# A change to a kernel

A Trainium2 kernel in raw Bass. Each change is traced through the code before it is run; then its result is given, and at the end why.

## The inputs

From the reference program:

~~~python
kernel_name = 'mk_prb_d1_jaxref_r2_949864'
_drawn_inputs = setup_inputs
def setup_inputs(seed: int=0):
    np.random.seed(seed)
    _w = jnp.asarray
    def _L0_attn_setup():
        import jax, jax.numpy as jnp
        import numpy as np
        D_MODEL = 512
        NHEAD = 16
        WIN = 128
        key = jax.random.key(seed)
        k0, k1, k2 = jax.random.split(key, 3)
        B, S = (4, 2048)
        x = jax.random.normal(k0, (B, S, D_MODEL), dtype=jnp.float32)
        Wqkv = jax.random.normal(k1, (D_MODEL, 3 * D_MODEL), dtype=jnp.float32) * 0.02
        bqkv = jnp.zeros((3 * D_MODEL,), dtype=jnp.float32)
        Wout = jax.random.normal(k2, (D_MODEL, D_MODEL), dtype=jnp.float32) * 0.02
        bout = jnp.zeros((D_MODEL,), dtype=jnp.float32)
        return {'x': x, 'Wqkv': Wqkv, 'bqkv': bqkv, 'Wout': Wout, 'bout': bout}
    _L0_attn_in = _L0_attn_setup()
    def _L0_ffn_setup():
        import jax, jax.numpy as jnp
        import numpy as np
        def _bitlinear(x, w_latent):
            scale = jax.lax.stop_gradient(jnp.clip(jnp.mean(jnp.abs(w_latent), axis=1, keepdims=True), 1e-05, None))
            tern = jnp.clip(jnp.round(w_latent / scale), -1.0, 1.0)
            w = w_latent + jax.lax.stop_gradient(tern - w_latent)
            return x @ (w * scale).T
        key = jax.random.key(seed)
        ks = jax.random.split(key, 6)
        dim, hidden, rank = (512, 2048, 16)
        B, S = (4, 2048)
        x = jax.random.normal(ks[0], (B, S, dim), dtype=jnp.float32)
        w_fc = 0.02 * jax.random.normal(ks[1], (hidden, dim), dtype=jnp.float32)
        w_proj = 0.02 * jax.random.normal(ks[2], (dim, hidden), dtype=jnp.float32)
        u = 0.02 * jax.random.normal(ks[3], (hidden, rank), dtype=jnp.float32)
        v = 0.02 * jax.random.normal(ks[4], (rank, dim), dtype=jnp.float32)
        fast_b = jax.random.normal(ks[5], (rank, rank), dtype=jnp.float32)
        gate = jnp.float32(0.05)
        return {'x': x, 'fast_b': fast_b, 'w_fc': w_fc, 'w_proj': w_proj, 'u': u, 'v': v, 'gate': gate}
    _L0_ffn_in = _L0_ffn_setup()
    _d = {'L0_attn_x': _L0_attn_in['x'], 'L0_attn_Wqkv': _L0_attn_in['Wqkv'], 'L0_attn_bqkv': _L0_attn_in['bqkv'], 'L0_attn_Wout': _L0_attn_in['Wout'], 'L0_attn_bout': _L0_attn_in['bout'], 'L0_ffn_fast_b': _L0_ffn_in['fast_b'], 'L0_ffn_w_fc': _L0_ffn_in['w_fc'], 'L0_ffn_w_proj': _L0_ffn_in['w_proj'], 'L0_ffn_u': _L0_ffn_in['u'], 'L0_ffn_v': _L0_ffn_in['v'], 'L0_ffn_gate': _L0_ffn_in['gate']}
    _x0 = _d['L0_attn_x']
    _d['L0_attn_x'] = jax.random.normal(jax.random.fold_in(jax.random.key(seed), 1), (1, 8192, 512), dtype=_x0.dtype)
    del _x0
    return _d
def setup_inputs(seed=0):
    import zlib
    import numpy as np
    out = dict(_drawn_inputs(seed))
    spreads = {'L0_attn_bqkv': (0.0, 0.8), 'L0_attn_bout': (0.0, 2.0)}
    factors = {'L0_attn_Wqkv': 30.347,
     'L0_ffn_fast_b': 8.0,
     'L0_ffn_u': 8.0,
     'L0_ffn_v': 8.0,
     'L0_attn_Wout': 6.109}
    for name, (base, spread) in spreads.items():
        noise = np.random.default_rng([zlib.crc32(name.encode()), seed]).standard_normal(out[name].shape)
        drawn = base * np.exp(spread * noise) if base else spread * noise
        out[name] = jnp.asarray(drawn.astype(out[name].dtype))
    for name, factor in factors.items():
        out[name] = (out[name] * factor).astype(out[name].dtype)
    return out
~~~

## The kernel

This version passes the check below. Parts that the changes do not touch are left out, as marked.

~~~python
from contextlib import ExitStack
from dataclasses import dataclass
import concourse.bass as bass
from concourse import mybir
F32 = mybir.dt.float32
F32R = mybir.dt.float32r
BF16 = mybir.dt.bfloat16
F16 = mybir.dt.float16
ALU = mybir.AluOpType
ACT = mybir.ActivationFunctionType
AX_X = mybir.AxisListType.X
P = 128
D = 512
DC = D // P
H = 16
DH = D // H
HC = P // DH
EPS = 1e-5
MIN_SCALE = 1e-5
NEG = -1e30
SCORE_SCALE = 1.0 / float(D) ** 0.5
# ... lines 22 to 33 left out
def identity_on_pool(pool, nc, ident, zeroed, ready):
    nc.gpsimd.memset(ident[:, :], 0.0).then_inc(zeroed, 1)
    pool.wait_ge(zeroed, 1)
    nc.gpsimd.affine_select(out=ident[:, :], in_=ident[:, :], compare_op=ALU.not_equal, fill=1.0,
                            base=0, pattern=[[-1, P]], channel_multiplier=1).then_inc(ready, 1)
# ... lines 39 to 41 left out
def prepare_feed_forward(nc, x, x_in, x_here, fast_b, w_fc, w_proj, u, v, gate, ident, fc_T, proj_T, fc_scale2, proj_scale,
# ... lines 43 to 45 left out
    R = v.shape[0]
    COLS = F // D
    UNITS = FB + DC * COLS
    BUFS = 8
    with ExitStack() as ctx:
        def sb(name, shape, dt=F32):
            return ctx.enter_context(nc.sbuf_tensor(name, shape, dt))
        def sem(name):
            return ctx.enter_context(nc.semaphore(name))
# ... lines 55 to 58 left out
        scale = sb("scale", [P, FB + DC])
# ... lines 60 to 85 left out
        def _(sp):
# ... lines 87 to 96 left out
        def _(pool):
# ... lines 98 to 106 left out
        def _(dve):
            def rows(n):
# ... lines 109 to 160 left out
            for n in range(FB // 4):
                dve.wait_ge(u_copied, n + 1)
                cols = slice(n * D, (n + 1) * D)
# ... lines 164 to 168 left out
        def _(pe):
            pe.wait_ge(ident_done, 1)
            for n in range(UNITS):
                if n < FB:
                    blk, first, src = n, 0, fc_in[:, n % BUFS, :]
                else:
                    blk, first = FB + (n - FB) // COLS, (n - FB) % COLS * D
# ... lines 176 to 204 left out
        def _(act):
# ... lines 206 to 221 left out
            for n in range(UNITS):
# ... lines 223 to 232 left out
                nc.scalar.activation(dst, turn_ps[:, n % 4, :].rearrange("p (k t) -> p k t", k=4), ACT.Sign,
                                     bias=neg_round[:, 0:1], scale=1.0).then_inc(copied, 1)
# ... lines 235 to 242 left out
def feed_forward_stage(nc, x, fast_b, w_fc, w_proj, u, v, gate, xT_dram, partial, weights):
    F = w_fc.shape[0]
    FB = F // P
    NB = D // P
    T = NB * P
# ... lines 248 to 250 left out
    with ExitStack() as ctx:
        def sb(name, shape, dt=F32):
            return ctx.enter_context(nc.sbuf_tensor(name, shape, dt))
        def sem(name):
            return ctx.enter_context(nc.semaphore(name))
        ident = sb("f_ident", [P, P])
# ... lines 257 to 313 left out
        def _(sp):
            def load_x(i):
                for b in range(NB):
                    wait(sp, xn_done, NB * (i - 1) + b + 1)
                    settle(sp, ticks)
                    sp.dma_start(x_in[:, b, :], block_rows(x, NB * i + b)).then_inc(x_here[b], 16)
            for b in range(NB):
                sp.sem_inc(stored[b], 16)
            def store_xT(i, par):
                for b in range(NB):
                    sp.wait_ge(xT_done, NB * i + b + 1)
# ... lines 325 to 329 left out
            def tile(i, par):
                if not is_last(i):
                    load_x(i + 1)
                if not (isinstance(i, int) and i == 0):
                    for b in range(NB):
                        sp.wait_ge(y_done, NB * (i - 1) + b + 1)
                        settle(sp, ticks)
                        sp.dma_start(block_rows(partial, NB * (i - 1) + b), y[:, b, :]).then_inc(stored[b], 16)
                for b in range(NB):
                    sp.dma_start(part_in[:, b, :], block_rows(x, NB * i + b)).then_inc(part_here[b], 16)
# ... lines 340 to 344 left out
            for b in range(NB):
                sp.wait_ge(y_done, NB * (NT - 1) + b + 1)
                sp.dma_start(block_rows(partial, NB * (NT - 1) + b), y[:, b, :]).then_inc(stored[b], 16)
            for b in range(NB):
                sp.wait_ge(stored[b], 16 * (NT + 1))
                sp.wait_ge(xT_stored[b], 32 * NT)
        @block.gpsimd
        def _(pool):
# ... lines 353 to 356 left out
            def tile(i, par):
# ... lines 358 to 360 left out
                for b in range(NB):
                    pool.wait_ge(down_taken, NB * i + b + 1)
                    pool.wait_ge(part_here[b], 16 * (i + 1))
                    nc.gpsimd.tensor_tensor(y[:, b, :], y[:, b, :], part_in[:, b, :], ALU.add).then_inc(y_done, 1)
            tiles(pool, tile)
        @block.scalar
        def _(act):
            def normalise(i, b):
                act.wait_ge(ln_step[b], 5 * i + 5)
                wait(act, x_turned, NB * i + b - 1)
                nc.scalar.activation(xn[:, b % 2, :], x_in[:, b, :], ACT.Identity, bias=stats[:, b, 3:4],
                                     scale=stats[:, b, 2:3]).then_inc(xn_done, 1)
# ... lines 373 to 377 left out
            def low_high(i, par):
                act.wait_ge(low_filled, i + 1)
                nc.scalar.copy(low[:, par, :], low_ps[:, :]).then_inc(low_hi_done, 1)
# ... lines 381 to 386 left out
            def square_hi(i, s):
# ... lines 388 to 390 left out
                nc.scalar.copy(sq_hi[:, s % 2, :], sq[:, s % 2, :]).then_inc(sq_hi_done, 1)
            def tile(i, par):
                for s in range(FB):
# ... lines 394 to 396 left out
                    nc.scalar.activation(relu[:, s % 2, :], up_ps[:, s % 2, :], ACT.Relu,
                                         scale=fc_scale2[:, s:s + 1]).then_inc(relu_done, 1)
# ... lines 399 to 412 left out
        def _(dve):
            def layernorm(i, b, stage):
# ... lines 415 to 425 left out
                else:
                    nc.vector.scalar_tensor_tensor(stats[:, b, 3:4], stats[:, b, 0:1], -1.0, stats[:, b, 2:3],
                                                   ALU.mult, ALU.mult).then_inc(ln_step[b], 1)
            def xT_low(i, par, b):
                dve.wait_ge(xT_hi_done, NB * i + b + 1)
                cols = slice(b * P, (b + 1) * P)
                nc.vector.tensor_tensor(xT_lo[:, par, :, cols], turn_bank(i, b).rearrange("p (c t) -> p c t", c=DC),
                                        xT_hi[:, par, :, cols].bitcast(F32), ALU.subtract).then_inc(xT_done, 1)
            def low_low(i, par):
                dve.wait_ge(low_hi_done, i + 1)
                rows = slice(DH, 2 * DH)
                nc.vector.tensor_tensor(low[rows, par, :], low_ps[rows, :], low[rows, par, :].bitcast(F32),
                                        ALU.subtract).then_inc(low_done, 1)
# ... lines 439 to 444 left out
            def square_lo(i, s):
                dve.wait_ge(sq_hi_done, FB * i + s + 1)
                nc.vector.tensor_tensor(sq_lo[:, s % 2, :], sq[:, s % 2, :], sq_hi[:, s % 2, :].bitcast(F32),
                                        ALU.subtract).then_inc(sq_lo_done, 1)
# ... lines 449 to 455 left out
            def tile(i, par):
                for s in range(FB):
# ... lines 458 to 460 left out
                    nc.vector.scalar_tensor_tensor(sq[:, s % 2, :], up_ps[:, s % 2, :], 0.0, relu[:, s % 2, :],
                                                   ALU.max, ALU.mult).then_inc(sq_done, 1)
# ... lines 463 to 482 left out
        def _(pe):
# ... lines 484 to 492 left out
            def low_rank(i, par):
                pe.wait_ge(xT_done, NB * (i + 1))
                wait(pe, low_done, i)
                for n in range(2 * DC):
                    k, pass_ = divmod(n, 2)
# ... lines 498 to 501 left out
            def up(i, par, s):
                n = FB * i + s
                cols = slice(s * P, (s + 1) * P)
# ... lines 505 to 541 left out
            for s in range(FB - LAG, FB):
                down(NT - 1, s)
def attention_stage(nc, loaded, xT_dram, partial, out):
    NBLK = partial.shape[0] // P
# ... lines 546 to 553 stand in the diff
            return ctx.enter_context(nc.sbuf_tensor(name, shape, dt))
        def sem(name):
            return ctx.enter_context(nc.semaphore(name))
        wqkv_raw, wout_raw, v_bias, qk_bias, bout_wide = loaded.tables
        wqkv_here, wout_here, biases_here = loaded.arrived
        wqkv_hi = sb("wqkv_hi", [P, DC, 3 * D], F32R)
        wqkv_lo = sb("wqkv_lo", [P, DC, 3 * D], F32R)
        wout_hi = sb("wout_hi", [P, DC, D], F32R)
# ... lines 562 to 583 stand in the diff
        pT_ps = ctx.enter_context(nc.psum_tensor("pT_ps", [P, 2, D], F32))
        job_ps = ctx.enter_context(nc.psum_tensor("job_ps", [P, 2, D], F32))
        w_hi_done, w_lo_done = sem("w_hi_done"), sem("w_lo_done")
        wout_hi_done, wout_lo_done = sem("wout_hi_done"), sem("wout_lo_done")
        wide_done, bias_summed, bias_added = sem("v_bias_wide_done"), sem("bias_summed"), sem("bias_added")
# ... lines 589 to 598 stand in the diff
        rcp_done = sem("rcp_done")
        normalised, last_head_normalised = sem("normalised"), sem("last_head_normalised")
        turned = sem("turned")
        pT_done = sem("pT_done")
        pv_done = sem("pv_done")
        oT_hi_done, oT_done = sem("oT_hi_done"), sem("oT_done")
        out_added, y_done = sem("out_added"), sem("y_done")
# ... lines 606 to 609 left out
        def where(t):
            return divmod(t, DC)
        def at(i, b):
            return b if i % XR else 1 - b
# ... lines 614 to 618 left out
            if i % XR:
                return xT[:, k, x_slot(i) - 1:x_slot(i) + 1, :]
            return xT[:, k, 0:2 * XR:2 * XR - 1, :]
        def keys_start(i):
# ... lines 623 to 634 stand in the diff
            i, c = where(t)
            if c == 3:
                return ("v", i + 1, 0) if 0 <= i < NT - 1 else None
            if c == 0:
                return ("v", i, 1) if 2 * i + 2 < NBLK else None
            return ("out", i - 1, c - 1) if 1 <= i <= NT else None
        def a_bank(t):
            return 3 * t % 2
        def pv_bank(t):
            return (3 * (t + 1) + 1) % 2
        def b_bank(t):
            return (3 * t + 2) % 2
# ... lines 647 to 653 stand in the diff
            if b is None:
                return None
            return (v_done, 2 * b[1] + b[2] + 2) if b[0] == "v" else (out_added, 2 * b[1] + b[2] + 1)
        def wait_job_bank(pe, n):
            n -= 2
            while n >= 0 and job_release(n) is None:
                n -= 2
            if n >= 0:
                pe.wait_ge(*job_release(n))
# ... lines 663 to 669 stand in the diff
            for s in range(t + 1):
                if job_a(s) is not None and (s < t or kind == "b"):
                    n += 1
                if job_b(s) is not None and s < t:
                    n += 1
            return n + 1
        A_NUMBER = [job_number(t, "a") for t in range(STEPS + 4)]
        B_NUMBER = [job_number(t, "b") for t in range(STEPS + 4)]
        @block.sync
        def _(sp):
            def load_x(j):
                if j >= XR - 1:
                    sp.wait_ge(job_filled, A_NUMBER[4 * (j - XR) + 5])
                for hl, xT in enumerate((xT_hi, xT_lo)):
                    for r in range(1 if j < 0 else 0, 2):
                        blk = (2 * j + 1 + r) % NBLK
                        sp.dma_start(xT[:, :, x_slot(j) + r, :].bitcast(F32), xT_rows(xT_dram, blk, hl)).then_inc(
                            x_here[j % XR], 16)
            def load_part(i, b):
                if i > 0:
                    sp.wait_ge(out_added, 2 * (i - 1) + b + 1)
                sp.dma_start(part_in[:, b, :], block_rows(partial, 2 * i + b)).then_inc(part_here[b], 16)
# ... lines 692 to 703 stand in the diff
                        if i < NT:
# ... lines 705 to 738 stand in the diff
            for u in range(2):
                copy_keys(u)
            for t in range(STEPS + 3):
                b = job_b(t - 1)
                if b and b[0] == "out":
                    add_bias(b[1], b[2])
                if t < STEPS:
                    normalise_last_head(t, 0)
                if job_a(t) is not None and where(job_a(t))[0] % 2 == 0:
                    copy_keys(job_a(t))
                if t < STEPS:
                    normalise_last_head(t, 1)
            add_bias(NT - 1, 1)
        @block.scalar
# ... lines 753 to 794 stand in the diff
                nc.scalar.copy(wqkv_hi[:, :, cols], wqkv_raw[:, :, cols]).then_inc(w_hi_done, 1)
            act.wait_ge(wout_here, 16)
            nc.scalar.copy(wout_hi[:, :, :], wout_raw[:, :, :]).then_inc(wout_hi_done, 1)
# ... lines 798 to 809 stand in the diff
                if b and b[0] == "v":
                    take_v(b[1], b[2], B_NUMBER[t - 1], b_bank(t - 1))
                for h in range(HC):
                    if 1 <= t <= STEPS:
                        copy_pT(t - 1, 1, h)
# ... lines 815 to 821 stand in the diff
                    if h == 0 and 1 <= t <= STEPS:
                        oT_high(t - 1)
                    if t < STEPS:
                        copy_pT(t, 0, h)
        @block.vector
# ... lines 827 to 844 stand in the diff
                    dve.wait_ge(exped, 8 * t + first + 2)
                    nc.vector.reciprocal(sum_rcp[:, heads], prob_sum[:, heads]).then_inc(rcp_done, 1)
# ... lines 847 to 871 stand in the diff
                if i > 0:
                    dve.wait_ge(y_stored[b], 16 * i)
                nc.vector.tensor_tensor(y[:, b, :], job_ps[:, bank, :], part_in[:, b, :], ALU.add).then_inc(out_added, 1)
            dve.wait_ge(biases_here, 48)
            nc.vector.tensor_copy(v_bias_wide[:, :, :], v_bias[:, :].unsqueeze(2).to_broadcast([P, DC, P])
                                  ).then_inc(wide_done, 1)
            for n, part in enumerate(SPLIT_ORDER):
                cols = slice(part * D, (part + 1) * D)
                dve.wait_ge(w_hi_done, n + 1)
                nc.vector.tensor_tensor(wqkv_lo[:, :, cols], wqkv_raw[:, :, cols],
# ... lines 882 to 896 stand in the diff
                    add_out(b[1], b[2], B_NUMBER[t - 1], b_bank(t - 1))
                if t < STEPS:
# ... lines 899 to 905 stand in the diff
                    oT_low(t - 1)
                if t < STEPS:
                    normalise(t, 1)
            add_out(NT - 1, 1, B_NUMBER[STEPS + 2], b_bank(STEPS + 2))
        @block.tensor
        def _(pe):
            PASSES = 3
            def pass_of(n):
                k, pass_ = divmod(n, PASSES)
                return k, pass_ == 1, pass_ == 2
            def project_qk(u, bank, first, last_):
# ... lines 917 to 927 left out
            def project_v(i, r, bank, first, last_):
                for n in range(first, last_):
# ... lines 930 to 932 left out
                    last = nc.tensor.matmul(job_ps[:, bank, :], a[:, k, x_slot(i) + r, :], w[:, k, 2 * D:3 * D],
                                            start=(n == 0), stop=(n == PASSES * DC - 1))
                return last
            def project_out(i, b, bank, first, last_):
                for n in range(first, last_):
# ... lines 938 to 944 stand in the diff
            def run_a(t, part):
                u = job_a(t)
                if u is None:
                    return
                i, c = where(u)
                if part == 0:
# ... lines 951 to 953 left out
                each = 2 * PASSES * DC // QUARTERS
                last = project_qk(u, a_bank(t), part * each, (part + 1) * each)
                if part == QUARTERS - 1:
                    last.then_inc(job_filled, 1)
            def run_b(t, part):
# ... lines 959 to 962 left out
                if part == 0:
                    wait_job_bank(pe, 3 * t + 2)
                    if kind == "out" and r == 0:
                        pe.wait_ge(oT_done, 4 * i + 4)
                    if kind == "out" and i == 0 and r == 0:
                        pe.wait_ge(wout_lo_done, 1)
                each = PASSES * DC // QUARTERS
                last = (project_v if kind == "v" else project_out)(i, r, b_bank(t), part * each, (part + 1) * each)
                if part == QUARTERS - 1:
                    last.then_inc(job_filled, 1)
# ... lines 973 to 999 stand in the diff
                    pe.wait_ge(pT_done, n - 1)
                if h == HC - 1:
# ... lines 1002 to 1034 stand in the diff
            for k in range(DC):
                for g in range(HC):
                    strip = slice(g * DH, (g + 1) * DH)
                    last = nc.tensor.matmul(score_ps[strip, 0, :], v_bias_wide[:, k, strip], wout_raw[:, k, :],
                                            start=(k == 0), stop=(k == DC - 1), tile_position=(0, g * DH))
# ... lines 1040 to 1042 left out
            for c in range(DC):
                for n in range(PASSES * DC):
# ... lines 1045 to 1047 left out
                    last = nc.tensor.matmul(job_ps[:, 0, c * P:(c + 1) * P], w[:, k, D + c * P:D + (c + 1) * P],
                                            a[:, k, x_slot(-1) + 1, :], start=(n == 0), stop=(n == PASSES * DC - 1))
            last.then_inc(job_filled, 1)
            pe.wait_ge(w_lo_done, 2)
            project_v(-1, 1, 1, 0, PASSES * DC).then_inc(job_filled, 1)
            pe.wait_ge(k0_done, 1)
            pe.wait_ge(w_lo_done, 3)
            pe.wait_ge(x_here[0], 64)
# ... lines 1056 to 1062 stand in the diff
            for t in range(STEPS + 3):
                if t < STEPS:
                    scores(t, 0)
                for part in range(QUARTERS):
                    if 1 <= t <= STEPS:
                        turn_probs(t - 1, 1, part)
                    run_a(t, part)
                if t < STEPS:
                    scores(t, 1)
                if 1 <= t <= STEPS:
# ... lines 1073 to 1079 left out
class AttentionWeights:
# ... lines 1081 to 1084 left out
    def load(self, sp):
        nc = self.nc
        Wqkv, bqkv, Wout, bout = self.sources
        wqkv, wout, v_bias, qk_bias, bout_wide = self.tables
        wqkv_here, wout_here, biases_here = self.arrived
        for k in range(DC):
            sp.dma_start(wqkv[:, k, :], Wqkv[k * P:(k + 1) * P, :]).then_inc(wqkv_here, 16)
        sp.dma_start(wout[:, :, :], Wout.rearrange("(c p) n -> p c n", p=P)).then_inc(wout_here, 16)
        with nc.allow_non_contiguous_dma("a bias vector, once"):
            sp.dma_start(v_bias[:, :], bqkv[2 * D:3 * D].rearrange("(c p) -> p c", p=P)).then_inc(biases_here, 16)
            sp.dma_start(qk_bias[:, :], bqkv[0:2 * D].rearrange("(c p) -> p c", p=P)).then_inc(biases_here, 16)
        sp.dma_start(bout_wide[:, :], bout.partition_broadcast(P)).then_inc(biases_here, 16)
def attention(nc, x, Wqkv, bqkv, Wout, bout, partial):
    HELD["attention"] = (Wqkv, bqkv, Wout, bout)
def feed_forward(nc, x, partial, fast_b, w_fc, w_proj, u, v, gate, out):
    xT_dram = nc.dram_tensor("xT", [2 * x.shape[0], x.shape[1]], F32, kind="Internal").ap()
    with ExitStack() as ctx:
        def sb(name, shape, dt=F32):
            return ctx.enter_context(nc.sbuf_tensor(name, shape, dt))
        def sem(name):
            return ctx.enter_context(nc.semaphore(name))
        weights = AttentionWeights(nc, HELD["attention"],
                                   (sb("wqkv_raw", [P, DC, 3 * D]), sb("wout_raw", [P, DC, D]),
                                    sb("v_bias", [P, DC]), sb("qk_bias", [P, 2 * DC]), sb("bout_wide", [P, D])),
# ... lines 1109 to 1113 left out
def build(nc, x, Wqkv, bqkv, Wout, bout, fast_b, w_fc, w_proj, u, v, gate, out):
    rows = x.rearrange("b s d -> (b s) d")
    partial = nc.dram_tensor("partial", rows.shape, F32, kind="Internal").ap()
    attention(nc, rows, Wqkv, bqkv, Wout, bout, partial)
    feed_forward(nc, rows, partial, fast_b, w_fc, w_proj, u, v, gate, out.rearrange("b s d -> (b s) d"))
def kernel(**inputs):
# ... lines 1120 to 1125 left out
    for name in _INS:
# ... lines 1127 to 1130 left out
        args.append(nc.dram_tensor(f"in_{name}", a.shape, mb.dt.from_np(a.dtype), kind="ExternalInput").ap())
    shape = inputs["L0_attn_x"].shape
    args.append(nc.dram_tensor("out", shape, F32, kind="ExternalOutput").ap())
# ... lines 1134 to 1136 left out
~~~

## The check

Each version is built for the chip and then run in the instruction-level simulator with its race detector on. The run must end, and the outputs must be finite and agree with the reference within bounds. A version can fail by a data race, a semaphore race, a deadlock, NaN or inf, wrong values, a read of memory that it has not written, or a refusal by the build. The simulator fills memory that was never written with NaN and refuses most reads of bytes that still belong to an earlier tile.

## Change 1, to the kernel above

~~~diff
--- before.py
+++ after.py
@@ -546,8 +546,12 @@
     NT = NBLK // 2
     T = 2 * P
     STEPS = DC * NT
-    VR = 6
+    VR = 5
     XR = 3
+    HALF = P // 2
+    KEYS = 2 * P + HALF
+    OR = 6
+    FAR = -NEG * SCORE_SCALE
     ctx = ExitStack()
     with ctx:
         def sb(name, shape, dt):
@@ -562,22 +566,21 @@
         wout_lo = sb("wout_lo", [P, DC, D], F32R)
         v_bias_wide = sb("v_bias_wide", [P, DC, P], F32)
         out_bias = sb("out_bias", [P, D], F32)
-        mask = sb("mask", [P, 3 * P], F32)
+        mask = sb("mask", [P, KEYS], F32)
         ident = sb("ident", [P, P], F32)
         xT_hi = sb("xT_hi", [P, DC, 2 * XR, P], F32R)
         xT_lo = sb("xT_lo", [P, DC, 2 * XR, P], F32R)
-        q_hi = sb("q_hi", [P, DC, 2, P], F32R)
-        q_lo = sb("q_lo", [P, DC, 2, P], F32R)
-        k_hi = sb("k_hi", [P, DC, 6, P], F32R)
-        k_lo = sb("k_lo", [P, DC, 6, P], F32R)
+        queries = sb("queries", [P, DC, 2, P], F32)
+        keys = sb("keys", [P, DC, 6, P], F32)
         values = sb("values", [P, VR, D], F32)
-        probs = wqkv_raw[:, 0:2, :].rearrange("p a (u k) -> p (a u) k", k=3 * P)
+        half_on = sb("values_half_on", [P, VR, D], F32)
+        probs = wqkv_raw.rearrange("p a n -> p (a n)")[:, 0:2 * HC * KEYS].rearrange("p (u k) -> p u k", k=KEYS)
         neg_max = sb("neg_max", [P, 2 * HC], F32)
         prob_sum = sb("prob_sum", [P, 2 * HC], F32)
         sum_rcp = sb("sum_rcp", [P, 2 * HC], F32)
         pT = wqkv_raw[:, 2:4, :].rearrange("p a (h w k) -> p (a h) w k", w=6, k=P)
-        oT_hi = sb("oT_hi", [P, 2, DC, T], F32R)
-        oT_lo = sb("oT_lo", [P, 2, DC, T], F32R)
+        oT_hi = sb("oT_hi", [P, OR, T], F32R)
+        oT_lo = sb("oT_lo", [P, OR, T], F32R)
         part_in = wout_raw[:, 0:2, :]
         y = wout_raw[:, 2:4, :]
         score_ps = ctx.enter_context(nc.psum_tensor("score_ps", [P, HC, D], F32))
@@ -589,10 +592,12 @@
         zeroed, ident_done, mask_done = sem("ident_zeroed"), sem("ident_done"), sem("mask_done")
         x_here = [sem(f"xT_here{r}") for r in range(XR)]
         job_filled = sem("job_filled")
-        k0_hi, k0_done = sem("k0_hi"), sem("k0_done")
-        qk_hi_done, qk_done = sem("qk_hi_done"), sem("qk_done")
+        k0_done = sem("k0_done")
+        q_done, k_done = sem("q_done"), sem("k_done")
         keys_copied = sem("keys_copied")
         v_done = sem("v_done")
+        edge_zeroed = sem("edge_zeroed")
+        v_moved = sem("v_moved")
         scored = sem("scored")
         maxed = sem("maxed")
         exped = sem("exped")
@@ -623,12 +628,14 @@
             return 0 if i % 2 else 2
         def new_keys_at(i):
             return keys_start(i) + 2
-        def window(i, b):
-            first, last = max(2 * i - 1 + b, 0), min(2 * i + 1 + b, NBLK - 1)
-            base = 2 * i - 1 + b
-            return slice((first - base) * P, (last - base + 1) * P)
-        def blocks_seen(i, b):
-            return range(0 if 2 * i - 1 + b >= 0 else 1, 3 if 2 * i + 1 + b < NBLK else 2)
+        def half_rows(s):
+            return slice(s * HALF, (s + 1) * HALF)
+        def first_key(i, b, s):
+            return max(0, -((2 * i - 1 + b) * P + s * HALF))
+        def last_key(i, b, s):
+            return min(KEYS, (NBLK - (2 * i - 1 + b)) * P - s * HALF)
+        def at_edge(i, b):
+            return 2 * i + b == 0 or 2 * i + b == NBLK - 1
         def job_a(t):
             return t + 2 if t + 2 < STEPS else None
         def job_b(t):
@@ -647,7 +654,7 @@
         def job_release(n):
             t, k = divmod(n, 3)
             if k == 0:
-                return (qk_done, job_a(t) + 1) if job_a(t) is not None else None
+                return (k_done, job_a(t) + 1) if job_a(t) is not None else None
             if k == 1:
                 return (oT_done, t) if 1 <= t <= STEPS else None
             b = job_b(t)
@@ -663,7 +670,7 @@
             elif n % 2 == 0:
                 pe.wait_ge(v_done, 2)
             else:
-                pe.wait_ge(qk_done, 2)
+                pe.wait_ge(k_done, 2)
         FIRST_JOBS = 5
         def job_number(t, kind):
             n = FIRST_JOBS
@@ -692,12 +699,23 @@
             def store_y(i, b):
                 sp.wait_ge(y_done, 2 * i + b + 1)
                 sp.dma_start(block_rows(out, 2 * i + b), y[:, b, :]).then_inc(y_stored[b], 16)
+            def move_values(m):
+                sp.wait_ge(v_done, m + 1)
+                if m >= VR:
+                    sp.wait_ge(pv_done, 4 * ((m - VR + 1) // 2) + 4)
+                sp.dma_start(half_on[HALF:P, (m - 1) % VR, :], values[0:HALF, m % VR, :]).then_inc(v_moved, 16)
+                sp.dma_start(half_on[0:HALF, m % VR, :], values[HALF:P, m % VR, :]).then_inc(v_moved, 16)
             for j in range(-1, XR - 1):
                 load_x(j)
             sp.wait_ge(wout_lo_done, 1)
             for b in range(2):
                 load_part(0, b)
+            sp.wait_ge(edge_zeroed, 1)
+            move_values(0)
+            move_values(1)
             for i in range(NT + 1):
+                if 2 * i + 2 < NBLK:
+                    move_values(2 * i + 2)
                 if 1 <= i:
                     for b in range(2):
                         store_y(i - 1, b)
@@ -705,34 +723,38 @@
                             load_part(i, b)
                 if i + XR - 1 < NT:
                     load_x(i + XR - 1)
+                if 2 * i + 3 < NBLK:
+                    move_values(2 * i + 3)
             for b in range(2):
                 sp.wait_ge(y_stored[b], 16 * NT)
         @block.gpsimd
         def _(pool):
             identity_on_pool(pool, nc, ident, zeroed, ident_done)
             nc.gpsimd.memset(mask[:, :], 0.0).then_inc(zeroed, 1)
+            nc.gpsimd.memset(half_on[0:HALF, (-1) % VR, :], 0.0).then_inc(edge_zeroed, 1)
             pool.wait_ge(zeroed, 2)
-            nc.gpsimd.affine_select(out=mask[:, 0:P], in_=mask[:, 0:P], compare_op=ALU.is_ge, fill=NEG,
-                                    base=0, pattern=[[1, P]], channel_multiplier=-1).then_inc(mask_done, 1)
-            nc.gpsimd.affine_select(out=mask[:, 2 * P:3 * P], in_=mask[:, 2 * P:3 * P], compare_op=ALU.is_ge,
-                                    fill=NEG, base=0, pattern=[[-1, P]], channel_multiplier=1).then_inc(mask_done, 1)
+            for s in range(2):
+                rows = half_rows(s)
+                nc.gpsimd.affine_select(out=mask[rows, 0:HALF], in_=mask[rows, 0:HALF], compare_op=ALU.is_ge, fill=NEG,
+                                        base=0, pattern=[[1, HALF]], channel_multiplier=-1).then_inc(mask_done, 1)
+                nc.gpsimd.affine_select(out=mask[rows, 2 * P:KEYS], in_=mask[rows, 2 * P:KEYS], compare_op=ALU.is_ge,
+                                        fill=NEG, base=0, pattern=[[-1, HALF]], channel_multiplier=1
+                                        ).then_inc(mask_done, 1)
+            pool.wait_ge(mask_done, 4)
             pool.wait_ge(bias_summed, 1)
             pool.wait_ge(wout_hi_done, 1)
             nc.gpsimd.tensor_tensor(wout_lo[:, :, :], wout_raw[:, :, :], wout_hi[:, :, :].bitcast(F32),
                                     ALU.subtract).then_inc(wout_lo_done, 1)
             pool.wait_ge(bias_added, 1)
             def normalise_last_head(t, b):
-                i, _ = where(t)
-                cols = window(i, b)
                 u = b * HC + HC - 1
                 pool.wait_ge(rcp_done, 2 * (2 * t + b) + 2)
-                nc.gpsimd.tensor_scalar(probs[:, u, cols], probs[:, u, cols], sum_rcp[:, u:u + 1], None, ALU.mult
+                nc.gpsimd.tensor_scalar(probs[:, u, :], probs[:, u, :], sum_rcp[:, u:u + 1], None, ALU.mult
                                         ).then_inc(last_head_normalised, 1)
             def copy_keys(u):
                 i, c = where(u)
-                pool.wait_ge(qk_done, u + 1)
-                nc.gpsimd.tensor_copy(k_hi[:, c, 0:2, :], k_hi[:, c, 4:6, :])
-                nc.gpsimd.tensor_copy(k_lo[:, c, 0:2, :], k_lo[:, c, 4:6, :]).then_inc(keys_copied, 1)
+                pool.wait_ge(k_done, u + 1)
+                nc.gpsimd.tensor_copy(keys[:, c, 0:2, :], keys[:, c, 4:6, :]).then_inc(keys_copied, 1)
             def add_bias(i, b):
                 pool.wait_ge(out_added, 2 * i + b + 1)
                 nc.gpsimd.tensor_tensor(y[:, b, :], y[:, b, :], out_bias[:, :], ALU.add).then_inc(y_done, 1)
@@ -753,42 +775,37 @@
         def _(act):
             def take_v(i, r, number, bank):
                 act.wait_ge(job_filled, number)
-                if i >= 2:
-                    act.wait_ge(pv_done, 4 * i - 4)
+                m = 2 * i + 1 + r
+                if m >= VR:
+                    act.wait_ge(pv_done, 4 * ((m - VR + 1) // 2) + 4)
+                    act.wait_ge(v_moved, 32 * (m - VR + 1))
                 nc.scalar.copy(values[:, (2 * i + 1 + r) % VR, :], job_ps[:, bank, :]).then_inc(v_done, 1)
             def exp(t, b, h):
-                i, _ = where(t)
-                cols = window(i, b)
                 u = b * HC + h
                 act.wait_ge(maxed, 8 * t + u + 1)
-                nc.scalar.activation(probs[:, u, cols], probs[:, u, cols], ACT.Exp, bias=neg_max[:, u:u + 1], scale=-1.0,
+                nc.scalar.activation(probs[:, u, :], probs[:, u, :], ACT.Exp, bias=neg_max[:, u:u + 1], scale=-1.0,
                                      accum_out=prob_sum[:, u:u + 1]).then_inc(exped, 1)
             def copy_pT(t, b, h):
                 i, _ = where(t)
-                seen = blocks_seen(i, b)
-                first = 3 * at(i, b)
+                first, count = 3 * at(i, b), 2 + h % 2
                 act.wait_ge(turned, 8 * t + b * HC + h + 1)
                 if t >= 1:
                     act.wait_ge(pv_done, t)
-                nc.scalar.copy(pT[:, h, first + seen.start:first + seen.stop, :].rearrange("p w t -> p (w t)"),
-                               pT_ps[:, h % 2, seen.start * P:seen.stop * P]).then_inc(pT_done, 1)
+                nc.scalar.copy(pT[:, h, first:first + count, :].rearrange("p w t -> p (w t)"),
+                               pT_ps[:, h % 2, 0:count * P]).then_inc(pT_done, 1)
             def oT_high(t):
                 i, c = where(t)
                 act.wait_ge(pv_done, t + 1)
-                if i >= 2 and c == 0:
-                    act.wait_ge(job_filled, B_NUMBER[4 * (i - 1) + 2])
-                nc.scalar.copy(oT_hi[:, i % 2, c, :], job_ps[:, pv_bank(t), 0:T]).then_inc(oT_hi_done, 1)
-            def qk_high(u, number, bank):
+                if i >= 1 and c == OR - DC:
+                    act.wait_ge(job_filled, B_NUMBER[4 * i + 2])
+                nc.scalar.copy(oT_hi[:, t % OR, :], job_ps[:, pv_bank(t), 0:T]).then_inc(oT_hi_done, 1)
+            def take_q(u, number, bank):
                 i, c = where(u)
                 act.wait_ge(job_filled, number)
                 if u >= DC:
                     act.wait_ge(scored, 2 * (u - DC) + 2)
-                nc.scalar.activation(q_hi[:, c, :, :].rearrange("p b t -> p (b t)"), job_ps[:, bank, 0:T], ACT.Identity,
-                                     bias=qk_bias[:, c:c + 1], scale=1.0)
-                half = new_keys_at(i)
-                nc.scalar.activation(k_hi[:, c, half:half + 2, :].rearrange("p b t -> p (b t)"),
-                                     job_ps[:, bank, T:2 * T], ACT.Identity,
-                                     bias=qk_bias[:, DC + c:DC + c + 1], scale=1.0).then_inc(qk_hi_done, 1)
+                nc.scalar.activation(queries[:, c, :, :].rearrange("p b t -> p (b t)"), job_ps[:, bank, 0:T],
+                                     ACT.Identity, bias=qk_bias[:, c:c + 1], scale=1.0).then_inc(q_done, 1)
             act.wait_ge(wqkv_here, 64)
             for part in SPLIT_ORDER:
                 cols = slice(part * D, (part + 1) * D)
@@ -798,12 +815,12 @@
             act.wait_ge(biases_here, 48)
             act.wait_ge(job_filled, 1)
             for c in range(DC):
-                last = nc.scalar.activation(k_hi[:, c, keys_start(0) + 1, :], job_ps[:, 0, c * P:(c + 1) * P], ACT.Identity,
+                last = nc.scalar.activation(keys[:, c, keys_start(0) + 1, :], job_ps[:, 0, c * P:(c + 1) * P], ACT.Identity,
                                             bias=qk_bias[:, DC + c:DC + c + 1], scale=1.0)
-            last.then_inc(k0_hi, 1)
+            last.then_inc(k0_done, 1)
             take_v(-1, 1, 2, 1)
             for u in range(2):
-                qk_high(u, 3 + u, u)
+                take_q(u, 3 + u, u)
             take_v(0, 0, 5, 0)
             for t in range(STEPS + 3):
                 b = job_b(t - 1)
@@ -815,7 +832,7 @@
                     if t < STEPS:
                         exp(t, 0, h)
                 if job_a(t) is not None:
-                    qk_high(job_a(t), A_NUMBER[t], a_bank(t))
+                    take_q(job_a(t), A_NUMBER[t], a_bank(t))
                 for h in range(HC):
                     if t < STEPS:
                         exp(t, 1, h)
@@ -827,18 +844,26 @@
         def _(dve):
             def find_max(t, b):
                 i, _ = where(t)
-                cols = window(i, b)
                 dve.wait_ge(scored, 2 * t + b + 1)
                 if t >= 1:
                     dve.wait_ge(turned, 8 * (t - 1) + HC * (b + 1))
                 for h in range(HC):
                     u = b * HC + h
-                    nc.vector.tensor_tensor_reduce(out=probs[:, u, cols], in0=score_ps[:, h, cols], in1=mask[:, cols],
-                                                   scale=-SCORE_SCALE, scalar=3e38, op0=ALU.add, op1=ALU.min,
-                                                   accum_out=neg_max[:, u:u + 1]).then_inc(maxed, 1)
+                    if not at_edge(i, b):
+                        nc.vector.tensor_tensor_reduce(out=probs[:, u, :], in0=score_ps[:, h, 0:KEYS], in1=mask[:, :],
+                                                       scale=-SCORE_SCALE, scalar=3e38, op0=ALU.add, op1=ALU.min,
+                                                       accum_out=neg_max[:, u:u + 1]).then_inc(maxed, 1)
+                        continue
+                    for s in range(2):
+                        rows, first, last = half_rows(s), first_key(i, b, s), last_key(i, b, s)
+                        outside = slice(0, first) if first else slice(last, KEYS)
+                        nc.vector.memset(probs[rows, u, outside], FAR)
+                        done = nc.vector.tensor_tensor_reduce(out=probs[rows, u, first:last],
+                                                              in0=score_ps[rows, h, first:last], in1=mask[rows, first:last],
+                                                              scale=-SCORE_SCALE, scalar=3e38, op0=ALU.add, op1=ALU.min,
+                                                              accum_out=neg_max[rows, u:u + 1])
+                    done.then_inc(maxed, 1)
             def normalise(t, b):
-                i, _ = where(t)
-                cols = window(i, b)
                 for pair in range(2):
                     first = b * HC + 2 * pair
                     heads = slice(first, first + 2)
@@ -847,25 +872,20 @@
                     dve.wait_ge(rcp_done, 2 * (2 * t + b) + pair + 1)
                     for u in range(first, first + 2):
                         if u % HC < HC - 1:
-                            nc.vector.tensor_scalar(probs[:, u, cols], probs[:, u, cols], sum_rcp[:, u:u + 1], None,
+                            nc.vector.tensor_scalar(probs[:, u, :], probs[:, u, :], sum_rcp[:, u:u + 1], None,
                                                     ALU.mult).then_inc(normalised, 1)
             def oT_low(t):
                 i, c = where(t)
                 dve.wait_ge(oT_hi_done, t + 1)
-                nc.vector.tensor_tensor(oT_lo[:, i % 2, c, :], job_ps[:, pv_bank(t), 0:T],
-                                        oT_hi[:, i % 2, c, :].bitcast(F32), ALU.subtract).then_inc(oT_done, 1)
-            def qk_low(u, bank):
+                nc.vector.tensor_tensor(oT_lo[:, t % OR, :], job_ps[:, pv_bank(t), 0:T],
+                                        oT_hi[:, t % OR, :].bitcast(F32), ALU.subtract).then_inc(oT_done, 1)
+            def take_k(u, bank):
                 i, c = where(u)
                 half = new_keys_at(i)
-                dve.wait_ge(qk_hi_done, u + 1)
-                nc.vector.scalar_tensor_tensor(q_lo[:, c, :, :].rearrange("p b t -> p (b t)"), job_ps[:, bank, 0:T],
-                                               qk_bias[:, c:c + 1],
-                                               q_hi[:, c, :, :].rearrange("p b t -> p (b t)").bitcast(F32),
-                                               ALU.add, ALU.subtract)
-                nc.vector.scalar_tensor_tensor(k_lo[:, c, half:half + 2, :].rearrange("p b t -> p (b t)"),
-                                               job_ps[:, bank, T:2 * T], qk_bias[:, DC + c:DC + c + 1],
-                                               k_hi[:, c, half:half + 2, :].rearrange("p b t -> p (b t)").bitcast(F32),
-                                               ALU.add, ALU.subtract).then_inc(qk_done, 1)
+                dve.wait_ge(q_done, u + 1)
+                nc.vector.tensor_scalar(keys[:, c, half:half + 2, :].rearrange("p b t -> p (b t)"),
+                                        job_ps[:, bank, T:2 * T], qk_bias[:, DC + c:DC + c + 1], None, ALU.add
+                                        ).then_inc(k_done, 1)
             def add_out(i, b, number, bank):
                 dve.wait_ge(job_filled, number)
                 dve.wait_ge(part_here[b], 16 * (i + 1))
@@ -882,15 +902,9 @@
                                         wqkv_hi[:, :, cols].bitcast(F32), ALU.subtract).then_inc(w_lo_done, 1)
             dve.wait_ge(bias_summed, 1)
             nc.vector.tensor_tensor(out_bias[:, :], score_ps[:, 0, :], bout_wide[:, :], ALU.add).then_inc(bias_added, 1)
-            dve.wait_ge(mask_done, 2)
-            dve.wait_ge(k0_hi, 1)
-            for c in range(DC):
-                last = nc.vector.scalar_tensor_tensor(k_lo[:, c, keys_start(0) + 1, :], job_ps[:, 0, c * P:(c + 1) * P],
-                                                      qk_bias[:, DC + c:DC + c + 1],
-                                                      k_hi[:, c, keys_start(0) + 1, :].bitcast(F32), ALU.add, ALU.subtract)
-            last.then_inc(k0_done, 1)
+            dve.wait_ge(mask_done, 4)
             for u in range(2):
-                qk_low(u, u)
+                take_k(u, u)
             for t in range(STEPS + 3):
                 b = job_b(t - 1)
                 if b and b[0] == "out":
@@ -899,7 +913,7 @@
                     find_max(t, 0)
                     normalise(t, 0)
                 if job_a(t) is not None:
-                    qk_low(job_a(t), a_bank(t))
+                    take_k(job_a(t), a_bank(t))
                 if t < STEPS:
                     find_max(t, 1)
                 if 1 <= t <= STEPS:
@@ -938,7 +952,7 @@
                     k, o_low, w_low = pass_of(n)
                     w = wout_lo if w_low else wout_hi
                     a = oT_lo if o_low else oT_hi
-                    last = nc.tensor.matmul(job_ps[:, bank, :], a[:, i % 2, k, at(i, b) * P:(at(i, b) + 1) * P],
+                    last = nc.tensor.matmul(job_ps[:, bank, :], a[:, (DC * i + k) % OR, at(i, b) * P:(at(i, b) + 1) * P],
                                             w[:, k, :], start=(n == 0), stop=(n == PASSES * DC - 1))
                 return last
             QUARTERS = 4
@@ -973,27 +987,23 @@
             def scores(t, b):
                 i, c = where(t)
                 if b == 0:
-                    pe.wait_ge(qk_done, t + 1)
+                    pe.wait_ge(k_done, t + 1)
                 if t or b:
                     pe.wait_ge(maxed, 8 * t + HC * b)
                 if b == 0 and i % 2:
                     pe.wait_ge(keys_copied, DC * (i // 2) + c + 1)
-                place = at(i, b)
-                cols = window(i, b)
-                seen = blocks_seen(i, b)
-                first = keys_start(i) + b
-                for pass_ in range(PASSES):
-                    q = q_lo if pass_ == 1 else q_hi
-                    keys = k_lo if pass_ == 2 else k_hi
-                    for h in range(HC):
-                        rows = slice(h * DH, (h + 1) * DH)
-                        last = nc.tensor.matmul(score_ps[:, h, cols], q[rows, c, place, :],
-                                                keys[rows, c, first + seen.start:first + seen.stop, :],
-                                                start=(pass_ == 0), stop=(pass_ == PASSES - 1),
-                                                tile_position=(h * DH, 0))
+                for h in range(HC):
+                    rows = slice(h * DH, (h + 1) * DH)
+                    window = keys[rows, c, :, :].rearrange("p a t -> p (a t)")
+                    for s in range(2):
+                        start = (keys_start(i) + b) * P + s * HALF
+                        first, last_ = first_key(i, b, s), last_key(i, b, s)
+                        last = nc.tensor.matmul(score_ps[half_rows(s), h, first:last_],
+                                                queries[rows, c, at(i, b), half_rows(s)],
+                                                window[:, start + first:start + last_],
+                                                start=True, stop=True, tile_position=(h * DH, s * HALF))
                 last.then_inc(scored, 1)
             def turn_probs(t, b, h):
-                i, _ = where(t)
                 u = b * HC + h
                 n = 8 * t + u
                 if n >= 2:
@@ -1002,33 +1012,51 @@
                     pe.wait_ge(last_head_normalised, 2 * t + b + 1)
                 else:
                     pe.wait_ge(normalised, (HC - 1) * (2 * t + b) + h + 1)
-                for w in blocks_seen(i, b):
-                    last = nc.tensor.transpose(pT_ps[:, h % 2, w * P:(w + 1) * P], probs[:, u, w * P:(w + 1) * P],
+                for w in range(2):
+                    start = w * P + h % 2 * HALF
+                    last = nc.tensor.transpose(pT_ps[:, h % 2, w * P:(w + 1) * P], probs[:, u, start:start + P],
                                                ident[:, :])
+                if h % 2:
+                    both = probs[:, u - 1:u + 1, :].rearrange("p u k -> p (u k)")[:, 2 * P:3 * P]
+                    last = nc.tensor.transpose(pT_ps[:, 1, 2 * P:3 * P], both, ident[:, :])
                 last.then_inc(turned, 1)
             def probs_times_values(t):
                 i, c = where(t)
                 bank = pv_bank(t)
                 wait_job_bank(pe, 3 * (t + 1) + 1)
                 if c == 0:
-                    pe.wait_ge(v_done, min(2 * i + 3, NBLK))
+                    pe.wait_ge(v_moved, 32 * min(2 * i + 3, NBLK))
                 pe.wait_ge(pT_done, 8 * t + 2 * HC)
-                parts = []
-                for blk in (2 * i, 2 * i + 1):
-                    first, second = (3 * place + blk - (2 * i - 1 + at(i, place)) for place in range(2))
-                    parts.append((blk, slice(0, 2), slice(first, second + 1, second - first)))
-                for b, blk in enumerate((2 * i - 1, 2 * i + 2)):
-                    if 0 <= blk < NBLK:
-                        place = at(i, b)
-                        seen = 3 * place + 2 * b
-                        parts.append((blk, slice(place, place + 1), slice(seen, seen + 1)))
-                for n, (blk, places, seen) in enumerate(parts):
-                    for h in range(HC):
-                        head = c * HC + h
-                        strip = slice(h * DH, (h + 1) * DH)
-                        last = nc.tensor.matmul(job_ps[strip, bank, places.start * P:places.stop * P],
-                                                values[:, blk % VR, head * DH:(head + 1) * DH], pT[:, h, seen, :],
-                                                start=(n == 0), stop=(n == len(parts) - 1), tile_position=(0, h * DH))
+                for s in range(2):
+                    for part in range(5):
+                        for h in range(HC):
+                            head = c * HC + h
+                            strip = slice(h * DH, (h + 1) * DH)
+                            odd = h % 2
+                            v = half_on if s != odd else values
+                            base = 2 * i - 1 + (s if odd else 0)
+                            rows, row = slice(0, P), 0
+                            if part == 0:
+                                blk, places = base + 1, slice(0, 2)
+                                first, second = (3 * place + 1 - at(i, place) for place in range(2))
+                                seen = slice(first, second + 1, second - first)
+                            elif part < 3:
+                                b = part - 1
+                                blk, place = base + 2 * b, at(i, b)
+                                places, seen = slice(place, place + 1), slice(3 * place + b, 3 * place + b + 1)
+                                if blk < 0 and not odd and s == 0:
+                                    continue
+                            else:
+                                b = part - 3 if odd else 4 - part
+                                if 2 * i + b == (0 if odd else NBLK - 1):
+                                    continue
+                                place, rows, row = at(i, b), half_rows(odd), odd * HALF
+                                blk = base + b + (-1 if odd else 2)
+                                places, seen = slice(place, place + 1), slice(3 * place + 2, 3 * place + 3)
+                            out_ = job_ps[strip, bank, 0:T].rearrange("p (a t) -> p a t", t=P)[:, places, half_rows(s)]
+                            last = nc.tensor.matmul(out_, v[rows, blk % VR, head * DH:(head + 1) * DH],
+                                                    pT[rows, h | 1 if part > 2 else h, seen, half_rows(s)],
+                                                    start=(part == 0), stop=(part == 4), tile_position=(row, h * DH))
                 last.then_inc(pv_done, 1)
             pe.wait_ge(wide_done, 1)
             pe.wait_ge(wout_here, 16)
@@ -1056,7 +1084,7 @@
             project_qk(0, 0, 0, 2 * PASSES * DC).then_inc(job_filled, 1)
             pe.wait_ge(v_done, 1)
             project_qk(1, 1, 0, 2 * PASSES * DC).then_inc(job_filled, 1)
-            pe.wait_ge(qk_done, 1)
+            pe.wait_ge(k_done, 1)
             project_v(0, 0, 0, 0, PASSES * DC).then_inc(job_filled, 1)
             pe.wait_ge(bias_added, 1)
             pe.wait_ge(ident_done, 1)
~~~

### Trace

1. Hunks in order.
- Constants: `VR` 6 to 5, new `HALF`=64, `KEYS`=320, `OR`=6, `FAR`.
- Buffers: `mask` [P,320]; `queries` and `keys` replace hi/lo pairs; `half_on` is new; `probs` is re-viewed over `wqkv_raw`; `oT_*` becomes a ring of 6.
- Semaphores: `q_done`, `k_done`, `edge_zeroed`, `v_moved`; `k0_done` moves to ScalarE.
- Helpers: `first_key`, `last_key`, `at_edge`.
- SP: `move_values`. Pool: four mask selects, a memset of `half_on`, one key copy.
- ScalarE: `take_v`, `exp`, `copy_pT`, `oT_high`, `take_q`. VectorE: `find_max`, `normalise`, `oT_low`, `take_k`.
- TensorE: `project_out`, `scores`, `turn_probs`, `probs_times_values`.

2. Sizes. NBLK=64, NT=32, STEPS=128. Per partition, q pair 8192 to 4096 B, k pair 24576 to 12288, values 12288 to 10240, oT pair 16384 to 12288, mask 1536 to 1280, `half_on` +10240. The total falls. `probs` takes elements 0 to 2559 of 6144; `pT` begins at 3072, so they are disjoint.

3. Mask. Query r of a half and key column j differ by j-128-r, so the window needs r <= j <= r+256. Columns 0:64 keep j-r>=0; columns 256:320 keep r-j'>=0. Both halves get both selects, 4 increments, and VectorE waits `mask_done, 4`. This takes the select's channel index as counted from the slice's first partition.

4. Keys and scores. For even i the largest window is (2+1)*128+64=448, ending at 768, the exact width. At i=0,b=0: s=0 starts at 256 with first 128, so column 384, slot 3; s=1 starts at 320 with first 64, again 384. Slot 3 is written by ScalarE under `k0_done`, which PE awaits. At i=31,b=1, last_key is 256 and 192, so block 64 is never touched.

5. Does `take_k(u)` overwrite keys in use? It waits `q_done, u+1`; ScalarE first waits `scored, 2*(u-DC)+2`. For u=8 (slots 4,5) that is scored 10, tile 1, whose `scores` waited `keys_copied`, so Pool's read is finished too. For u=4 (slots 2,3), scored 2 covers tile 0. `copy_keys(8)` waits k_done 9, after scored 10. The queries follow the same chain, and the PSUM bank passes ScalarE, then VectorE, then PE by `k_done`. No overlap survives.

6. Score matmuls. Head h uses row tile 32h and bank h, halves at partitions 0 and 64. The Trainium skill's PSUM page says `first_mm` clears only the written quadrants of the bank, so s=1 leaves s=0 intact. Only one row tile writes each bank. Output is 320 columns, under 512.

7. Edge columns. `find_max` memsets columns 0:128 or 0:64 at block 0, and 256:320 or 192:320 at block 63, then reduces exactly the written score columns. Exp(-FAR+neg_max) gives 0. One `maxed` per head remains, so 8 per step as the waits count. Memset and reduce write disjoint bytes, on VectorE's FIFO queue.

8. Transposes. Even heads take columns 0:256, odd heads 64:320. The third transpose flattens two heads and takes 256:384: even columns 256:320 land in rows 0:64, odd columns 0:64 in rows 64:128. Odd `copy_pT` copies three blocks, even two, and PV reads the tail with `h | 1`. Before the odd transpose, its even neighbour's `normalised` wait has already been passed; `find_max` awaits all four `turned`.

9. PV indices. i=1 (at = b): part 0 uses seen 1,3; i=2 (at = 1-b): seen 0,4; both give w=1-b. Even tail s=0 is block 2i+1+b, rows 0:64; odd tail s=0 is shifted block 2i-2+b, rows 64:128; odd s=1 is block 2i-1+b, rows 64:128. All match the keys. Part 0 covers both places and starts; part 4 is never skipped (even: 2i=63 impossible; odd: 2i+1=0 impossible). The s=1 start clears bits, not the finished s=0 data.

10. Could an uninitialised half be multiplied by zero probability? At i=0 shifted block -1 is slot 4: rows 0:64 are memset, rows 64:128 come from move 0. At i=31, block 64 reads `values` slot 4, block 59, and shifted 63's upper rows hold move 59's data. Finite times zero stays zero.

11. Is row tiling safe in PV? Part 3 and 4 use rows 0:64 for even and 64:128 for odd heads in one bank, but different strips, hence different quadrants; each strip keeps its own 64-row tile. The skill measured errors for row tiles in the same bank and quadrant, though it quotes a vendor warning at bank level. The shown per-quadrant behaviour leaves no same-quadrant pair of disjoint row tiles.

12. Ring reuse with VR=5. Block n of `values`, lower shifted n and upper shifted n-1 are last read by tile (n+1)//2; with n=m-5 this is the awaited `4*((m-VR+1)//2)+4`. But `move_values(4)` overwrites the zeroed slot-4 half with no such wait. Is tile 0 done? It needs v_done 5, produced by ScalarE's step 5; in step 4 ScalarE ran `oT_high(3)`, which waits `pv_done, 4`. That line orders it.

13. `v_moved` is shared by several DMAs; can a later move fill a count? PE waits 96 at pv(0); move 3 needs v_done 4, from a v job PE fills in step 3, after pv(0). In the middle, i=15 waits 1056 and move 33 needs the job of step 63, after pv(60). At i=31 it waits 2048, all 64 moves. ScalarE's `v_moved, 32*(m-VR+1)` follows its pv_done wait: for m=7, pv_done 8 implies PE already saw 160, needing 96; for m=63, 1952 against 1888. Counts cannot be borrowed.

14. Deadlock. Move 2i+2 needs v_done 2i+3 (ScalarE step 4i+1) and pv_done 4i (PE step 4i), both before pv(4i) of step 4i+1. It precedes `store_y(i-1)`, whose jobs are at 4i+1 and 4i+2. Move 2i+3 needs step 4i+4, before anything the next SP iteration must supply. The SP order advances.

15. oT ring. t=4i+2 replaces tile i-1's first slot and waits `B_NUMBER[4i+2]`, the second out job of tile i-1. c=0 and 1 replace tile i-2's slots, covered by that wait one tile earlier. That job is in PE step 4i+2, ahead of ScalarE's step 4i+3. Reads use (4i+k)%6, matching.

16. Weighing. The riskiest new access is the DMA over the zeroed half of `half_on` slot 4, closed by `act.wait_ge(pv_done, t + 1)` in `oT_high(3)`. Remaining doubt lies in mixed tile shapes and the select's partition base. The forecast is a pass.

Verdict before the run: it passes the check (chance of passing: 84 in 100).

### Result

The version passed the check. It also gave the right result on a Trainium2 chip.

## Why change 1 passed

A near version failed with a data race:

~~~text
RaceCondition: Serialization hazard (Pool instruction with Q7 core 0 reading SBUF partitions 64-79 then Pool instruction with Q7 core 4 reading SBUF partitions 64-79): the earlier instruction is Pool instruction #151 and engine Pool is only synchronized with Pool instructions through #146 when the current instruction issues; two Q7 cores both reading, or both writing, the same 16 SBUF partitions at the same time can corrupt data and hang the Pool engine (seen on trn2 hardware). Make the Pool engine wait for the earlier instruction's completion before it issues the current one.
Earlier instruction:
[cut]
~~~

From that version to this one (the hunks that bear on the fault; 7 others are left out):

~~~diff
--- before.py
+++ after.py
@@ -743,4 +741,5 @@
                                         fill=NEG, base=0, pattern=[[-1, HALF]], channel_multiplier=1
                                         ).then_inc(mask_done, 1)
+            pool.wait_ge(mask_done, 4)
             pool.wait_ge(bias_summed, 1)
             pool.wait_ge(wout_hi_done, 1)
~~~

The place most easily broken is the Pool queue after the new mask selects. They used to start at partition 0. The `s=1` selects now act on `mask[rows, ...]` with rows 64 to 127. Cores count from the start partition, so core 0 serves partitions 64-79 there. The next compute instruction, the full-height `wout_lo` subtraction, gives partitions 64-79 to core 4.

The Trainium skill's GPSIMD page says that consecutive Pool instructions are no barrier between cores and that a completion wait is needed. That two cores merely reading the same 16 partitions is a hazard comes from the message.

`pool.wait_ge(mask_done, 4)` keeps it right: all four selects must complete first. The near version lacks it. Its remaining waits, `bias_summed` and `wout_hi_done`, are raised by other engines and say nothing about the selects. Its message has core 0, then core 4, on partitions 64-79, with Pool synchronized only through #146 while #151 was outstanding. #151 is likely the last select and the later instruction likely the subtraction. Among the selects, cores 0 to 3 serve 0-63 and then 64-127, so no two cores share partitions.

The 7 other differing hunks are left out, so what they change cannot be read here. In this version `take_k` waits `q_done, u + 1`, so `k_done` implies `q_done`, and one wait suffices.

The trace in hindsight. The forecast was right, but the risk that the near version exposes was never closed. Step 3 counts four increments and names only VectorE's `mask_done, 4`; it passes over Pool's own wait and the shift of cores at start partition 64.

Step 9 is false in "i=2 (at = 1-b)". `at` tests `i % XR` with XR=3, so tile 2 has at = b and seen 1,4-1=3; seen 0,4 belongs to i=0, 3, 6.

Steps 13 to 15 place `probs_times_values` and `run_b` in PE steps whose calls are left out. Step 3 assumed the select's channel base. The run supports that base and the mixed tile shapes of step 11, in the simulator and on the chip. Step 5 correctly closes the `keys` and `queries` chain.

To carry over. When a change moves a Pool compute instruction to a nonzero start partition, map its cores from that start and check for a wait on its completion before the next Pool instruction that gives the same partitions to another core.
